# A change to a kernel

A Trainium2 kernel in raw Bass. Each change is traced through the code before it is run; then its result is given, and at the end why.

## The inputs

The reference program's inputs, by name, type and shape:

~~~text
L0_attn_x: float32 [4, 1024, 256]
L0_attn_wq: float32 [256, 256]
L0_attn_bq: float32 [256]
L0_attn_wk: float32 [256, 256]
L0_attn_bk: float32 [256]
L0_attn_wv: float32 [256, 256]
L0_attn_bv: float32 [256]
L0_attn_wo: float32 [256, 256]
L0_attn_bo: float32 [256]
L0_ffn_wqkv: float32 [2, 256, 1536]
L0_ffn_q_scale: float32 [2, 64]
L0_ffn_k_scale: float32 [2, 64]
L0_ffn_wo: float32 [2, 512, 256]
L0_ffn_ln_g: float32 [2, 256]
L0_ffn_ln_b: float32 [2, 256]
L0_ffn_w1: float32 [2, 256, 1364]
L0_ffn_b1: float32 [2, 1364]
L0_ffn_w2: float32 [2, 682, 256]
L0_ffn_b2: float32 [2, 256]
~~~

## The kernel

This version passes the check below. Parts that the changes do not touch are left out, as marked.

~~~python
import concourse.bass as bass
import numpy as np
from concourse import mybir
from contextlib import ExitStack
F32 = mybir.dt.float32
BF16 = mybir.dt.bfloat16
ALU = mybir.AluOpType
ACT = mybir.ActivationFunctionType
AX = mybir.AxisListType
P = 128
B, T, D = 4, 1024, 256
KD = D // P
NT = T // P
CH = 512
NC = T // CH
TC = CH // P
H1, HD1 = 16, 16
HG = 4
NG = H1 // HG
GF = HG * HD1
VW = 32
TERMS = ((0, 0), (0, 1), (0, 2), (1, 0), (1, 1), (2, 0))
STK = len(TERMS) * HD1
# ... lines 24 to 30 left out
    def __init__(self, sem, per, credit=0):
        self.sem, self.per, self.credit = sem, per, credit
    def of(self, iteration, item):
        return iteration * self.per + (item + 1 + self.credit)
def wait_apart(eng, passed, sem, value):
    eng.wait_ge(sem, value)
    eng.sem_inc(passed, 1)
def prepare(nc, x_all, ident, neg_half, passed, a):
    with ExitStack() as ctx:
        sb = lambda name, shape, dt=F32: ctx.enter_context(nc.sbuf_tensor(name, shape, dt))
        ps = lambda name, shape: ctx.enter_context(nc.psum_tensor(name, shape, F32))
        sem = lambda name: ctx.enter_context(nc.semaphore(name))
# ... lines 43 to 56 left out
        turned = [ps(f"turned{i}", [P, CH]) for i in range(2)]
        v_ps = [ps(f"v_ps{i}", [P, CH]) for i in range(2)]
        qk_ps = [ps(f"qk_ps{i}", [P, CH]) for i in range(2)]
# ... lines 60 to 83 left out
        def _(sp):
# ... lines 85 to 105 left out
            for b in range(B):
                for t in range(NT):
                    sp.wait_ge(v_copied.sem, v_copied.of(b, t))
                    sp.dma_start(a["v_scratch"][b * NG:(b + 1) * NG, :, t, :].rearrange("g p n -> p g n"),
                                 v_out[:, t % 2].rearrange("p (g h) w -> p g (h w)", g=NG)).then_inc(v_stored[t % 2], 16)
                    if t % 4 == 3:
                        if t == 3 and b + 2 < B:
                            load_x(b + 2)
                        for m in range(2 * KD):
# ... lines 115 to 117 left out
                            for half in range(2):
                                g = b * NG + (m % KD) * 2 + half
                                sp.dma_start(a["qk_scratch"][m // KD, g, :, :, c0:c0 + CH].rearrange("s f t -> f s t"),
                                             parts[half * GF:(half + 1) * GF, i % 4]).then_inc(parts_stored[i % 4], 16)
# ... lines 122 to 126 left out
        def _(dve):
# ... lines 128 to 178 left out
        def _(pool):
# ... lines 180 to 188 left out
                    pool.wait_ge(mid_ready.sem, mid_ready.of(b, i))
                    pool.tensor_tensor(parts[:, i % 4, 2, :], rest[:, i % 2, :], parts[:, i % 4, 1, :],
                                       ALU.subtract).then_inc(low_ready.sem, 1)
                for i in range(NI):
                    pool.wait_ge(high_ready.sem, high_ready.of(b, i))
                    pool.wait_ge(low_ready.sem, low_ready.of(b, i - 2))
                    pool.tensor_tensor(rest[:, i % 2, :], full[:, i % 2, :], parts[:, i % 4, 0, :],
                                       ALU.subtract).then_inc(rest_ready.sem, 1)
                    if i % 4 >= 1:
                        low(i - 1)
                    if i % 4 == 3:
                        low(i)
        @block.scalar
        def _(act):
            act.sem_inc(xn_t_ready.sem, xn_t_ready.credit)
            act.sem_inc(full_ready.sem, full_ready.credit)
            act.wait_ge(scaled_bias, 1)
            with act.Fori(0, B) as b:
                def copy_turned(t):
                    act.wait_ge(turned_ready.sem, turned_ready.of(b, t))
                    act.wait_ge(qk_ready.sem, qk_ready.of(b, (t // TC + 1) * 2 * KD - 1 - NI))
                    act.copy(xn_t[:, :, t * P:(t + 1) * P],
                             turned[t % 2][:, 0:D].rearrange("p (k t) -> p k t", k=KD)).then_inc(xn_t_ready.sem, 1)
                def copy_qk(i):
                    m = i % (2 * KD)
                    act.wait_ge(qk_ready.sem, qk_ready.of(b, i))
                    act.wait_ge(rest_ready.sem, rest_ready.of(b, i - 2))
                    act.activation(full[:, i % 2, :], qk_ps[i % 2][:, :], ACT.Identity, bias=b_qk[:, m:m + 1],
                                   scale=HD1 ** -0.5 if m < KD else 1.0).then_inc(full_ready.sem, 1)
                for c in range(NC):
                    for t in range(c * TC, (c + 1) * TC):
                        copy_turned(t)
                    for i in range(c * 2 * KD, (c + 1) * 2 * KD):
                        copy_qk(i)
        @block.tensor
        def _(pe):
            pe.sem_inc(turned_ready.sem, turned_ready.credit)
            pe.sem_inc(v_ready.sem, v_ready.credit)
            pe.sem_inc(qk_ready.sem, qk_ready.credit)
            pe.wait_ge(weights_in, 96)
            with pe.Fori(0, B) as b:
                def turn(t):
                    pe.wait_ge(xn_ready.sem, xn_ready.of(b, t))
                    pe.wait_ge(xn_t_ready.sem, xn_t_ready.of(b, t - 2))
                    for k in range(KD):
                        mm = pe.transpose(turned[t % 2][:, k * P:(k + 1) * P], xn[:, t % 2, k * P:(k + 1) * P], ident[:, :])
                    mm.then_inc(turned_ready.sem, 1)
                def project_v(t):
                    pe.wait_ge(xn_t_ready.sem, xn_t_ready.of(b, t))
                    pe.wait_ge(v_copied.sem, v_copied.of(b, t - 2))
                    for k in range(KD):
                        mm = pe.matmul(v_ps[t % 2][:, 0:D], xn_t[:, k, t * P:(t + 1) * P], w_v[:, k, :],
                                       start=k == 0, stop=k == KD - 1)
                    mm.then_inc(v_ready.sem, 1)
                def project_qk(c, m):
                    i = c * 2 * KD + m
                    pe.wait_ge(full_ready.sem, full_ready.of(b, i - 2))
                    for k in range(KD):
                        mm = pe.matmul(qk_ps[i % 2][:, :], w_qk[:, k, m * P:(m + 1) * P], xn_t[:, k, c * CH:(c + 1) * CH],
                                       start=k == 0, stop=k == KD - 1)
                    mm.then_inc(qk_ready.sem, 1)
                for c in range(NC):
                    turn(c * TC)
                    for t in range(c * TC + 1, (c + 1) * TC):
                        turn(t)
                        project_v(t - 1)
                    project_v((c + 1) * TC - 1)
                    for m in range(2 * KD):
                        project_qk(c, m)
SETS = [(c, kt) for c in range(NC) for kt in range((c + 1) * TC)]
NS = len(SETS)
DIAGONAL = [n for n, (c, kt) in enumerate(SETS) if kt >= c * TC]
def first_query(c, kt):
    return max(0, kt - c * TC) * P
PIECES = [(qt, k0, min(CH, (qt + 1) * P - k0)) for qt in range(NT) for k0 in range(0, (qt + 1) * P, CH)]
# ... lines 264 to 271 stand in the diff
        ps = lambda name: ctx.enter_context(nc.psum_tensor(name, [P, CH], F32))
        sem = lambda name: ctx.enter_context(nc.semaphore(name))
# ... lines 274 to 301 stand in the diff
        att_ready = count("att_ready", NC, 1)
        att_stored = [sem(f"att_stored{c}") for c in range(NC)]
        stack_in = [sem(f"stack_in{s}") for s in range(SLOTS)]
        shift_ones = sem("shift_ones")
        LOAD = 16 * (2 * len(TERMS) + 1)
        block = ctx.enter_context(nc.Block())
        def groups(eng, group, first):
            first((0, 0))
            group((0, 0), None, (0, 1))
            with eng.Fori(0, B - 1) as r:
                for s in range(1, SLOTS + 1):
                    at = lambda s: (r + s // SLOTS, s % SLOTS)
# ... lines 314 to 319 stand in the diff
        def _(sp):
            for c in range(NC):
                sp.sem_inc(att_stored[c], 16)
            def load(g):
                slot = g % SLOTS
                if g >= SLOTS:
                    sp.wait_ge(pv_done.sem, when(pv_done, (g // SLOTS - 1, slot), NS, NS - 1))
                for r, (qp, kp) in enumerate(TERMS):
                    for stack, which, part in ((q_stack, 0, qp), (k_stack, 1, kp)):
                        sp.dma_start(stack[r * HD1:(r + 1) * HD1, slot, :, :],
                                     a["qk_scratch"][which, g, part].rearrange("(h d) t -> d h t", d=HD1))\
                            .then_inc(stack_in[slot], 16)
                sp.dma_start(v_sb[:, slot], a["v_scratch"][g]).then_inc(stack_in[slot], 16)
            def store(g, c):
# ... lines 334 to 346 stand in the diff
        def _(pe):
            for c in (pv_done, shift_ready):
                pe.sem_inc(c.sem, c.credit)
# ... lines 350 to 384 stand in the diff
                q0 = first_query(c, kt)
                pe.wait_ge(exp_done.sem, when(exp_done, group, NS * HG, n * HG + HG - 1))
                if n in DIAGONAL:
                    pe.wait_ge(masked.sem, when(masked, group, len(DIAGONAL), DIAGONAL.index(n)))
                if kt == 0:
# ... lines 390 to 468 stand in the diff
        @block.vector
# ... lines 470 to 493 stand in the diff
                dve.wait_ge(ot_ready.sem, when(ot_ready, group, NC, c))
                dve.reciprocal(inv_sum[:, c], ot[:, :, :, HD1]).then_inc(summed.sem, 1)
                dve.wait_ge(summed.sem, when(summed, group, NC, c))
                dve.wait_ge(att_stored[c], (group[0] * SLOTS + group[1]) * 16 + 16)
                dve.tensor_tensor(att[:, c], ot[:, :, :, 0:HD1],
# ... lines 499 to 514 stand in the diff
            groups(dve, group_work, first)
        @block.gpsimd
        def _(pool):
            pool.memset(k_stack[STK:STK + SHIFT, :, :, :], 1.0).then_inc(shift_ones, 1)
            def group_work(group, previous, following):
# ... lines 520 to 526 stand in the diff
def project_causal(nc, x_all, ident, neg_half, passed, a):
    with ExitStack() as ctx:
        sb = lambda name, shape, dt=F32: ctx.enter_context(nc.sbuf_tensor(name, shape, dt))
        ps = lambda name: ctx.enter_context(nc.psum_tensor(name, [P, CH], F32))
        sem = lambda name: ctx.enter_context(nc.semaphore(name))
        count = lambda name, credit=0, per=NT: Count(sem(name), per, credit)
        w_o = sb("w_o", [P, KD, D])
        b_o = sb("b_o", [P, D])
        att = sb("att_in", [P, 4, NG, GF])
        att_t = sb("att_t", [P, 2, KD, P])
        x_bias = sb("x_bias", [P, 2, D])
        x1 = sb("x1", [P, 4, D])
        stats = sb("stats1", [P, 2, 6])
        mean_var = sb("mean_var1", [P, 4, 2])
        var_eps = sb("var_eps1", [P, 2])
        rstd = sb("rstd1", [P, 4])
        xn = sb("xn1", [P, 2, D])
        xn_t = sb("xn1_t", [P, NC, KD, CH])
        at_ps = [ps(f"at_ps{i}") for i in range(2)]
        y_ps = [ps(f"y_ps{i}") for i in range(2)]
        xt_ps = [ps(f"xt_ps{i}") for i in range(2)]
        weights_in = sem("w_o_in")
        att_in = [sem(f"att_in{i}") for i in range(4)]
        at_ready = count("at_ready", 4)
        att_t_ready = count("att_t_ready", 2)
        y_ready = count("y_ready", 2)
        x_bias_ready = count("x_bias_ready")
        x1_ready = count("x1_ready", 2)
        counted = count("counted1")
        averaged = count("averaged1")
        var_ready = count("var_ready1")
        rstd_ready = count("rstd_ready1")
        xn_ready = count("xn1_ready", 4)
        xt_ready = count("xt_ready", 2)
        xt_copied = count("xt_copied", 2)
        x1_stored = [sem(f"x1_stored{i}") for i in range(4)]
        xt_stored = [sem(f"xt_stored{i}") for i in range(NC)]
        block = ctx.enter_context(nc.Block())
        @block.sync
        def _(sp):
            sp.dma_start(w_o[:, :, :], a["wo"].rearrange("(k p) n -> p k n", p=P)).then_inc(weights_in, 16)
            sp.dma_start(b_o[:, :], a["bo"].partition_broadcast(P)).then_inc(weights_in, 16)
            for s in x1_stored + xt_stored:
                sp.sem_inc(s, 16)
            def load(i):
                b, t = i // NT, i % NT
                sp.wait_ge(at_ready.sem, at_ready.of(b, t - 4))
                sp.dma_start(att[:, t % 4], a["att_scratch"][b * NG:(b + 1) * NG, t * P:(t + 1) * P, :]
                             .rearrange("g p n -> p g n")).then_inc(att_in[t % 4], 16)
            for i in range(4):
                load(i)
            for i in range(B * NT):
                b, t = i // NT, i % NT
                sp.wait_ge(x1_ready.sem, x1_ready.of(b, t))
                sp.dma_start(a["x1_scratch"][b, t * P:(t + 1) * P, :], x1[:, t % 4]).then_inc(x1_stored[t % 4], 16)
                if i + 4 < B * NT:
                    load(i + 4)
                if t % TC == TC - 1:
                    c = t // TC
                    sp.wait_ge(xt_copied.sem, xt_copied.of(b, t))
                    sp.dma_start(a["xt_scratch"][b, :, :, c * CH:(c + 1) * CH].rearrange("k p t -> p k t"),
                                 xn_t[:, c]).then_inc(xt_stored[c], 16)
            for s in x1_stored:
                sp.wait_ge(s, 16 * (B * NT // 4 + 1))
            for s in xt_stored:
                sp.wait_ge(s, 16 * (B + 1))
        @block.tensor
        def _(pe):
            for c in (at_ready, y_ready, xt_ready):
                pe.sem_inc(c.sem, c.credit)
            pe.wait_ge(weights_in, 32)
            with pe.Fori(0, B) as b:
                def turn_att(t):
                    pe.wait_ge(att_in[t % 4], b * (16 * NT // 4) + 16 * (t // 4 + 1))
                    pe.wait_ge(att_t_ready.sem, att_t_ready.of(b, t - 2))
# ... lines 602 to 625 left out
        def _(act):
            for c in (att_t_ready, xt_copied):
                act.sem_inc(c.sem, c.credit)
            with act.Fori(0, B) as b:
                for s in range(NT + 3):
                    if s < NT:
                        act.wait_ge(at_ready.sem, at_ready.of(b, s))
                        act.wait_ge(y_ready.sem, y_ready.of(b, s - 2))
                        act.copy(att_t[:, s % 2], at_ps[s % 2][:, 0:D].rearrange("p (k t) -> p k t", k=KD))\
                           .then_inc(att_t_ready.sem, 1)
                    if s >= 3:
# ... lines 637 to 640 left out
                        act.copy(xn_t[:, c, :, (t % TC) * P:(t % TC + 1) * P],
                                 xt_ps[t % 2][:, 0:D].rearrange("p (k t) -> p k t", k=KD)).then_inc(xt_copied.sem, 1)
        @block.gpsimd
        def _(pool):
# ... lines 645 to 661 left out
        def _(dve):
# ... lines 663 to 685 left out
PAIRS = H2 // 2
PW = 2 * WIN
WPC = CH // WIN
UNITS = NT * PAIRS
GROUPS = UNITS // 2
# ... lines 691 to 697 left out
def layers(nc, ident, neg_half, passed, a):
    with ExitStack() as ctx:
        sb = lambda name, shape, dt=F32: ctx.enter_context(nc.sbuf_tensor(name, shape, dt))
        sem = lambda name: ctx.enter_context(nc.semaphore(name))
        count = lambda name, per, credit=0: Count(sem(name), per, credit)
        qkv_ps = ctx.enter_context(nc.psum_tensor("qkv_ps", [P, 3 * CH], F32))
        turn_ps, s0, s1, pt_ps, o_ps = [ctx.enter_context(nc.psum_tensor(n, [P, CH], F32))
                                        for n in ("turn_ps2", "s2_ps0", "s2_ps1", "pt_ps2", "o_ps2")]
        q_ps, v_ps, s_ps = qkv_ps[:, 0:2 * CH], qkv_ps[:, 2 * CH:3 * CH], (s0, s1)
        pair = ((s0, s1), (pt_ps, o_ps))
# ... lines 708 to 732 left out
        negmax = sb("negmax2", [P, 4, 2])
# ... lines 734 to 766 left out
        s_ready = count("s_ready2", UNITS, 8)
        s_masked = count("s_masked", 2 * UNITS, 4)
        exp_done = count("exp_done2", 2 * UNITS)
# ... lines 770 to 773 left out
        pv_done = count("pv_done2", GROUPS, 2)
        o_copied = count("o_copied2", NT, 1)
# ... lines 776 to 793 left out
        def _(sp):
            def load_qkv_weights(l):
                dmas = [(w_qkv[:, :, :], a["wqkv"][l].rearrange("(k p) n -> p k n", p=P))]
                half = HD2 // 2
                for j, name in ((0, "q_scale"), (2, "k_scale")):
                    dmas += [(head_scale[:, j, :], a[name][l].partition_broadcast(P)),
                             (head_scale[:, j + 1, 0:half], a[name][l, half:HD2].partition_broadcast(P)),
                             (head_scale[:, j + 1, half:HD2], a[name][l, 0:half].partition_broadcast(P))]
# ... lines 802 to 860 left out
        def _(pe):
            for c in (v_ready, turned, s_ready, pt_ready, pv_done, wo_ready):
                pe.sem_inc(c.sem, c.credit)
            pe.wait_ge(pads, 3)
            def project(it, w, part):
                if w == 0 and part == 0:
                    pe.wait_ge(qkv_go.sem, qkv_go.of(it, 0))
                if part < 2:
# ... lines 869 to 871 left out
                for k in range(KD):
                    mm = pe.matmul(qkv_ps[:, part * CH:(part + 1) * CH], x_in[:, k, w * P:(w + 1) * P],
                                   w_qkv[:, k, part * INNER:(part + 1) * INNER], start=k == 0, stop=k == KD - 1)
                if part == 1:
                    mm.then_inc(q_ready.sem, 1)
                if part == 2:
# ... lines 878 to 885 left out
            def attention(it):
                def scores(u):
# ... lines 888 to 892 left out
                    k0 = max(0, w - 1) * P
                    for h in range(2):
                        p, side = place(u, h)
                        r = slice(side * HD2, (side + 1) * HD2)
                        mm = pe.matmul(s_ps[u % 2][:, (h + 1) * PW - ((w + 1) * P - k0):(h + 1) * PW],
                                       q_t[r, w % 2, p, :], k_t[r, p, k0:(w + 1) * P], start=True, stop=True)
                    mm.then_inc(s_ready.sem, 1)
                def turn_probs(u):
# ... lines 901 to 905 left out
                    for h in range(2):
                        for kt in range(0 if w else 1, 2):
                            mm = pe.transpose(pt_ps[:, (h * 2 + kt) * P:(h * 2 + kt + 1) * P],
                                              p_sb[:, u % 4, h, kt * P:(kt + 1) * P], ident[:, :])
                    mm.then_inc(pt_ready.sem, 1)
                def values(g):
# ... lines 912 to 914 left out
                    if 2 * g % PAIRS == 0:
                        pe.wait_ge(o_copied.sem, o_copied.of(it, w - 1))
                    for h in range(2):
                        for kt in range(0 if w else 1, 2):
                            for u in (2 * g, 2 * g + 1):
                                p, side = place(u, h)
                                head = 2 * p + side
                                mm = pe.matmul(o_ps[side * HD2:(side + 1) * HD2, p * P:(p + 1) * P],
                                               v_sb[:, w - 1 + kt, head * HD2:(head + 1) * HD2],
                                               p_t[:, u % 4, h, kt, :], start=kt == (0 if w else 1), stop=kt == 1,
                                               tile_position=(0, side * HD2))
                    mm.then_inc(pv_done.sem, 1)
# ... lines 927 to 938 left out
            def feed_forward(it, more):
                def project_out(c, m):
# ... lines 941 to 945 left out
                    pe.wait_ge(o_copied.sem, o_copied.of(it, (c + 1) * WPC - 1))
# ... lines 947 to 965 left out
                def up(c, j):
# ... lines 967 to 970 left out
                    elif i == HT:
                        pe.wait_ge(hidden_ready.sem, hidden_ready.of(it, i - 1))
                    elif i == HT + 1:
                        pe.wait_ge(out_ready.sem, out_ready.of(it, KD - 1))
                    elif i > 1:
                        pe.wait_ge(hidden_ready.sem, hidden_ready.of(it, i - 2))
                    rows = P if j < HT - 1 else HL
                    for part in range(2):
                        f0 = part * HID + j * P
                        for k in range(KD):
                            mm = pe.matmul(up_pair(c, j)[part][0:rows, :], w_up[:, k, f0:f0 + rows], hn_t[:, c, k, :],
# ... lines 982 to 999 left out
                if more:
                    for part in range(3):
                        project(it + 1, 0, part)
                for j in range(2, HT):
                    up(0, j)
                if more:
                    for part in range(3):
                        project(it + 1, 1, part)
# ... lines 1008 to 1013 left out
                if more:
                    turn(it + 1, 0, 1)
                    for part in range(3):
                        project(it + 1, 2, part)
# ... lines 1018 to 1021 left out
            for w in range(AHEAD):
                for part in range(3):
                    project(0, w, part)
# ... lines 1025 to 1033 left out
        def _(act):
            for c in (squared, v_copied, turn_copied, pt_copied, o_copied):
# ... lines 1036 to 1040 left out
            def copy_v(it, w):
                act.wait_ge(v_ready.sem, v_ready.of(it, w))
                act.copy(v_sb[:, w, :], v_ps).then_inc(v_copied.sem, 1)
            def copy_turned(it, w, j):
                act.wait_ge(turned.sem, turned.of(it, 2 * w + j))
                if j == 0:
                    act.wait_ge(s_ready.sem, s_ready.of(it, (w - 1) * PAIRS - 1))
                dst = q_t[:, w % 2, :, :] if j == 0 else k_t[:, :, w * P:(w + 1) * P]
                act.copy(dst, turn_ps[:, :].rearrange("p (h t) -> p h t", h=PAIRS)).then_inc(turn_copied.sem, 1)
            def attention(it):
                def exponentials(u):
                    k0 = 0 if u // PAIRS else WIN
                    for h in range(2):
                        act.wait_ge(s_masked.sem, s_masked.of(it, 2 * u + h))
                        act.activation(p_sb[:, u % 4, h, k0:PW], p_sb[:, u % 4, h, k0:PW], ACT.Exp, scale=-1.0,
                                       bias=negmax[:, u % 4, h:h + 1],
                                       accum_out=total[:, u % 4, h:h + 1]).then_inc(exp_done.sem, 1)
                def copy_probs(u):
                    k0 = 0 if u // PAIRS else 1
                    act.wait_ge(pt_ready.sem, pt_ready.of(it, u))
                    act.wait_ge(pv_done.sem, pv_done.of(it, u // 2 - 2))
                    act.copy(p_t[:, u % 4, :, k0:2, :],
                             pt_ps[:, :].rearrange("p (h k t) -> p h k t", h=2, k=2)[:, :, k0:2, :])\
                       .then_inc(pt_copied.sem, 1)
                def copy_output(w):
                    act.wait_ge(pv_done.sem, pv_done.of(it, (w + 1) * PAIRS // 2 - 1))
                    if w == 0:
                        act.wait_ge(wo_ready.sem, wo_ready.of(it, -1))
                    act.copy(o_t[:, :, w * P:(w + 1) * P], o_ps[:, :].rearrange("p (h t) -> p h t", h=PAIRS))\
                       .then_inc(o_copied.sem, 1)
                for u in range(UNITS + 3):
# ... lines 1072 to 1074 left out
                    if u < UNITS:
                        exponentials(u)
# ... lines 1077 to 1131 left out
        def _(pool):
# ... lines 1133 to 1178 left out
            def feed_forward(it, more):
                for c in range(NC):
                    t = slice(c * TC, (c + 1) * TC)
# ... lines 1182 to 1194 left out
        def _(dve):
# ... lines 1196 to 1199 left out
            def sums(it, w):
                dve.wait_ge(squared.sem, squared.of(it, w))
                dve.wait_ge(clamped.sem, clamped.of(it, w - 1))
                dve.tensor_reduce(sum_sq[:, 0, :], heads(squares[:, :]), AX.X, ALU.add).then_inc(summed.sem, 1)
# ... lines 1204 to 1209 left out
            def times_sin(it, w):
# ... lines 1211 to 1214 left out
                half = HD2 // 2
                for j in range(2):
                    src = heads(qn[:, j * INNER:(j + 1) * INNER])
                    dst = heads(rot_s[:, j * INNER:(j + 1) * INNER])
                    for to in range(2):
                        o, i = slice(to * half, (to + 1) * half), slice((1 - to) * half, (2 - to) * half)
                        dve.tensor_tensor(dst[:, :, o], src[:, :, i], turn_by[:, w, 2 * j + 1, o].unsqueeze(1)
                                          .to_broadcast([P, H2, half]), ALU.mult).then_inc(sin_ready.sem, 1)
            def attention(it):
                def mask_scores(u):
                    k0 = 0 if u // PAIRS else WIN
                    for h in range(2):
                        if h == 0:
                            wait_apart(dve, passed, s_ready.sem, s_ready.of(it, u))
                            wait_apart(dve, passed, pt_ready.sem, pt_ready.of(it, u - 4))
                        dve.tensor_tensor_reduce(p_sb[:, u % 4, h, k0:PW], s_ps[u % 2][:, h * PW + k0:(h + 1) * PW],
                                                 band[:, k0:PW], 1.0, BIG, ALU.add, ALU.min,
                                                 negmax[:, u % 4, h:h + 1]).then_inc(s_masked.sem, 1)
                def invert_sums(u):
                    dve.wait_ge(exp_done.sem, exp_done.of(it, 2 * u + 1))
                    dve.reciprocal(inv_total[:, u % 4, :], total[:, u % 4, :]).then_inc(inv_sum.sem, 1)
                def scale_probs(u):
                    k0 = 0 if u // PAIRS else WIN
                    wait_apart(dve, passed, inv_sum.sem, inv_sum.of(it, u))
                    for h in range(2):
                        dve.tensor_scalar(p_sb[:, u % 4, h, k0:PW], p_sb[:, u % 4, h, k0:PW],
# ... lines 1241 to 1254 left out
            def feed_forward(it, more):
                def residual(c, m):
# ... lines 1257 to 1259 left out
                    s = slice(m + c * CH, m + (c + 1) * CH)
# ... lines 1261 to 1283 left out
                def output(c, m):
                    dve.wait_ge(down_ready.sem, down_ready.of(it, c * KD + m))
                    dve.wait_ge(out_stored[m], it * (16 * NC) + 16 * (c + 1))
                    s = slice(m + c * CH, m + (c + 1) * CH)
# ... lines 1288 to 1328 left out
def finish(nc, ident, a):
    with ExitStack() as ctx:
        sb = lambda name, shape, dt=F32: ctx.enter_context(nc.sbuf_tensor(name, shape, dt))
        sem = lambda name: ctx.enter_context(nc.semaphore(name))
# ... lines 1333 to 1342 left out
        def _(sp):
            for s in stored:
                sp.sem_inc(s, 16)
            def load(i):
                b, c = i // NC, i % NC
                if b:
                    sp.wait_ge(added.sem, added.of(b - 1, (c + 1) * TC - 1))
                sp.dma_start(y_t[:, c], a["xt_scratch"][b, :, :, c * CH:(c + 1) * CH].rearrange("k p t -> p k t"))\
                    .then_inc(loaded[c], 16)
                sp.dma_start(x1[:, c], a["x1_scratch"][b, c * CH:(c + 1) * CH, :].rearrange("(t p) d -> p t d", p=P))\
                    .then_inc(loaded[c], 16)
            for i in range(NC):
                load(i)
            for i in range(B * NC):
# ... lines 1357 to 1360 left out
                if i + NC < B * NC:
                    load(i + NC)
# ... lines 1363 to 1365 left out
        def _(pe):
# ... lines 1367 to 1377 left out
        def _(dve):
# ... lines 1379 to 1387 left out
def build(nc, a):
    with ExitStack() as ctx:
        sb = lambda name, shape, dt=F32: ctx.enter_context(nc.sbuf_tensor(name, shape, dt))
        ident = sb("ident", [P, P])
        ident_b = sb("ident_b", [P, P], BF16)
        causal_b = sb("causal_b", [P, P], BF16)
# ... lines 1394 to 1397 left out
        with nc.Block() as block:
            @block.gpsimd
            def _(pool):
                pool.memset(ident[:, :], 0.0).then_inc(zeroed, 1)
                pool.memset(ident_b[:, :], 0.0).then_inc(zeroed, 1)
                pool.memset(causal_b[:, :], 0.0).then_inc(zeroed, 1)
                pool.memset(neg_half[:, :], -0.5).then_inc(zeroed, 1)
                pool.wait_ge(zeroed, 4)
                for m in (ident, ident_b):
                    pool.affine_select(out=m[:, :], in_=m[:, :], compare_op=ALU.not_equal, fill=1.0, base=0,
                                       pattern=[[-1, P]], channel_multiplier=1).then_inc(drawn, 1)
                pool.affine_select(out=causal_b[:, :], in_=causal_b[:, :], compare_op=ALU.is_ge, fill=-1e30, base=0,
                                   pattern=[[-1, P]], channel_multiplier=1).then_inc(drawn, 1)
                pool.wait_ge(drawn, 3)
        with nc.sbuf_tensor("x_all", [P, B * NT, D], F32) as x_all:
            prepare(nc, x_all, ident, neg_half, passed, a)
            causal_attention(nc, ident, ident_b, causal_b, passed, a)
# ... lines 1415 to 1417 left out
def rotary_tables():
    f = np.float32
    half = np.arange(0, HD2, 2, dtype=f)
    inv_freq = (f(1.0) / f(10000.0) ** (half / f(HD2))).astype(f)
    t = np.arange(T, dtype=f)
    angle = t[:, None] * inv_freq[None, :]
    base = ((half + f(0.4 * HD2)) / f(1.4 * HD2)).astype(f)
# ... lines 1425 to 1435 left out
def kernel(**inputs):
# ... lines 1437 to 1440 left out
    arrays = {short: np.ascontiguousarray(inputs[name]) for short, name in _NAMES.items()}
    arrays["rotary"] = rotary_tables()
    a = {n: nc.dram_tensor(f"in_{n}", list(x.shape), mybir.dt.from_np(x.dtype), kind="ExternalInput").ap()
         for n, x in arrays.items()}
    scratch = {"v_scratch": ([B * NG, P, NT, HG * VW], F32), "qk_scratch": ([2, B * NG, 3, GF, T], BF16),
               "att_scratch": ([B * NG, T, GF], F32), "x1_scratch": ([B, T, D], F32), "xt_scratch": ([B, KD, P, T], F32)}
    for n, (shape, dt) in scratch.items():
# ... lines 1448 to 1450 left out
    r = run_bass_kernel_spmd(nc, [{f"in_{n}": x for n, x in arrays.items()}], core_ids=[0])
    return r.results[0]["out"]
~~~

## The check

Each version is built for the chip and then run in the instruction-level simulator with its race detector on. The run must end, and the outputs must be finite and agree with the reference within bounds. A version can fail by a data race, a semaphore race, a deadlock, NaN or inf, wrong values, a read of memory that it has not written, or a refusal by the build. The simulator fills memory that was never written with NaN and refuses most reads of bytes that still belong to an earlier tile.

## Change 1, to the kernel above

~~~diff
--- before.py
+++ after.py
@@ -264,8 +264,24 @@
 NP = len(PIECES)
 SHIFT = 2
 SLOTS = 4
-PIECES_AT = [5] * 8 + [4] * 2 + [0] * 2
-SHIFT_AT = {4: 0, 6: 1, 9: 2, 11: 3}
+HALF = HG // 2
+SR = SHIFT * HALF * NT
+def beside():
+    columns = [CH - first_query(*SETS[n]) for n in range(NS) for h in range(HG)]
+    pieces, shift, taken, upto, i = [], {}, 0, 0, 0
+    for at, cols in enumerate(columns):
+        upto += cols * 1.14
+        first = i
+        while i < NP * HG and taken < upto:
+            taken += PIECES[i % NP][2]
+            i += 1
+            if i == NP * HALF:
+                shift[at + 6] = 0
+            if i == NP * HG:
+                shift[min(at + 5, NS * HG - 1)] = 1
+        pieces.append(i - first)
+    return pieces, shift
+PIECES_AT, SHIFT_AT = beside()
 def causal_attention(nc, ident, ident_b, causal_b, passed, a):
     with ExitStack() as ctx:
         sb = lambda name, shape, dt=F32: ctx.enter_context(nc.sbuf_tensor(name, shape, dt))
@@ -274,28 +290,31 @@
         q_stack = sb("q_stack", [P, SLOTS, HG, T], BF16)
         k_stack = sb("k_stack", [P, SLOTS, HG, T], BF16)
         v_sb = sb("v_sb", [P, SLOTS, NT, HG * VW])
-        probs = sb("probs", [P, 2, HG, CH])
+        probs = sb("probs", [P, 3, HG, CH])
         piece_negmax = sb("piece_negmax", [P, HG, NP])
         negmax = sb("negmax", [P, HG, NT])
-        negmax_parts = sb("negmax_parts", [P, HG, NT, SHIFT], BF16)
+        negmax_parts = sb("negmax_parts", [P, 2, SHIFT, HALF, NT], BF16)
+        shift_sb = sb("shift_sb", [SR, 2, P], BF16)
         o_sb = sb("o_sb", [P, NC, CH])
         inv_sum = sb("inv_sum", [P, NC, TC, HG])
         att = sb("att", [P, NC, TC, HG, HD1])
         st_ps = [ps(f"st_ps{i}") for i in range(3)]
-        s_ps = [ps(f"s_ps{i}") for i in range(2)]
-        o_ps, ot_ps, shift_ps = ps("o_ps"), ps("ot_ps"), ps("shift_ps")
+        s_ps = [ps(f"s_ps{i}") for i in range(3)]
+        o_ps, ot_ps = ps("o_ps"), ps("ot_ps")
+        shift_ps = ot_ps
         def count(name, items, credit=0):
             return Count(sem(name), SLOTS * items, credit)
         st_ready = count("st_ready", NS * HG)
         exp_done = count("exp_done", NS * HG, 8)
         masked = count("masked", len(DIAGONAL))
-        pv_done = count("pv_done", NS, 2)
+        pv_done = count("pv_done", NS, 3)
         s_ready = count("s_ready", NP * HG)
-        piece_done = count("piece_done", NP * HG, 2)
-        joined = count("joined", 2 * HG)
-        parts_done = count("parts_done", 2 * HG)
-        shift_ready = count("shift_ready", HG * NC, HG * NC)
-        shift_done = count("shift_done", HG * NC, 1)
+        piece_done = count("piece_done", NP * HG, 3)
+        joined = count("joined", 2 * 2)
+        parts_done = count("parts_done", 2 * 2)
+        shift_ready = count("shift_ready", 2, 2)
+        shift_copied = count("shift_copied", 2)
+        shift_in = [sem(f"shift_in{i}") for i in range(2)]
         o_copied = count("o_copied", NC, 1)
         ot_ready = count("ot_ready", NC)
         summed = count("summed", NC)
@@ -314,6 +333,8 @@
                     group(at(s), at(s - 1), at(s + 1))
             for s in range(1, SLOTS):
                 group((B - 1, s), (B - 1, s - 1), (B - 1, s + 1) if s + 1 < SLOTS else None)
+        def shift_there(eng, group, half):
+            eng.wait_ge(shift_in[half], (group[0] * SLOTS + group[1]) * (16 * SHIFT) + 16 * SHIFT)
         def when(count, group, items, i):
             return count.of(group[0], group[1] * items + i)
         @block.sync
@@ -334,13 +355,26 @@
                 sp.wait_ge(att_ready.sem, when(att_ready, (g // SLOTS, g % SLOTS), NC, c))
                 sp.dma_start(a["att_scratch"][g, c * CH:(c + 1) * CH, :].rearrange("(t p) n -> p t n", p=P),
                              att[:, c].rearrange("p t h d -> p t (h d)")).then_inc(att_stored[c], 16)
+            def spread_shift(g, half):
+                sp.wait_ge(shift_copied.sem, when(shift_copied, (g // SLOTS, g % SLOTS), 2, half))
+                for part in range(SHIFT):
+                    sp.dma_start(q_stack[STK + part:STK + part + 1, g % SLOTS, half * HALF:(half + 1) * HALF, :],
+                                 shift_sb[part * HALF * NT:(part + 1) * HALF * NT, half, :]).then_inc(shift_in[half], 16)
             for g in range(SLOTS):
                 load(g)
+            spread_shift(0, 0)
+            spread_shift(0, 1)
             for g in range(B * NG):
+                if g >= 1:
+                    store(g - 1, 1)
+                    if g - 1 + SLOTS < B * NG:
+                        load(g - 1 + SLOTS)
+                if g + 1 < B * NG:
+                    spread_shift(g + 1, 0)
                 store(g, 0)
-                if g + SLOTS < B * NG:
-                    load(g + SLOTS)
-                store(g, 1)
+                if g + 1 < B * NG:
+                    spread_shift(g + 1, 1)
+            store(B * NG - 1, 1)
             for c in range(NC):
                 sp.wait_ge(att_stored[c], 16 * (B * NG + 1))
         @block.tensor
@@ -350,35 +384,29 @@
             pe.wait_ge(shift_ones, 1)
             def loaded(group):
                 pe.wait_ge(stack_in[group[1]], group[0] * LOAD + LOAD)
-            def score_pieces(group, items):
-                r, slot = group
-                for i in items:
-                    h, (qt, k0, kw) = i // NP, PIECES[i % NP]
-                    pe.wait_ge(piece_done.sem, when(piece_done, group, NP * HG, i - 2))
-                    last = k0 + kw == (qt + 1) * P
-                    mm = pe.matmul(s_ps[i % 2][:, 0:kw], q_stack[0:STK, slot, h, qt * P:(qt + 1) * P],
-                                   k_stack[0:STK, slot, h, k0:k0 + kw], start=True, stop=not last)
-                    if last:
-                        mm = pe.matmul(s_ps[i % 2][:, kw - P:kw], ident_b[:, :], causal_b[:, :], start=False, stop=True)
-                    mm.then_inc(s_ready.sem, 1)
-            def shift_rows(group, h, c):
-                pe.wait_ge(parts_done.sem, when(parts_done, group, 2 * HG, 2 * h + 1))
-                pe.wait_ge(shift_done.sem, when(shift_done, group, HG * NC, h * NC + c - 1))
-                for j in range(TC):
-                    mm = pe.matmul(shift_ps[STK:STK + SHIFT, j * P:(j + 1) * P], negmax_parts[:, h, c * TC + j, :],
-                                   ident_b[:, :], start=True, stop=True, tile_position=(0, STK))
-                mm.then_inc(shift_ready.sem, 1)
-            def shifted_scores(group, n):
-                r, slot = group
+            def score_piece(group, i):
+                slot, h, (qt, k0, kw) = group[1], i // NP, PIECES[i % NP]
+                pe.wait_ge(piece_done.sem, when(piece_done, group, NP * HG, i - 3))
+                last = k0 + kw == (qt + 1) * P
+                mm = pe.matmul(s_ps[i % 3][:, 0:kw], q_stack[0:STK, slot, h, qt * P:(qt + 1) * P],
+                               k_stack[0:STK, slot, h, k0:k0 + kw], start=True, stop=not last)
+                if last:
+                    mm = pe.matmul(s_ps[i % 3][:, kw - P:kw], ident_b[:, :], causal_b[:, :], start=False, stop=True)
+                mm.then_inc(s_ready.sem, 1)
+            def shift_rows(group, half):
+                pe.wait_ge(parts_done.sem, when(parts_done, group, 2 * 2, 2 * half + 1))
+                pe.matmul(shift_ps[0:SR, 0:P], negmax_parts[:, half].rearrange("p s h t -> p (s h t)"), ident_b[:, :],
+                          start=True, stop=True).then_inc(shift_ready.sem, 1)
+            def shifted_score(group, i):
+                slot, n, h = group[1], i // HG, i % HG
                 c, kt = SETS[n]
                 q0 = first_query(c, kt)
-                for h in range(HG):
-                    i = n * HG + h
-                    pe.wait_ge(exp_done.sem, when(exp_done, group, NS * HG, i - 3))
-                    pe.wait_ge(shift_done.sem, when(shift_done, group, HG * NC, h * NC + c))
-                    pe.matmul(st_ps[i % 3][:, q0:CH], k_stack[0:STK + SHIFT, slot, h, kt * P:(kt + 1) * P],
-                              q_stack[0:STK + SHIFT, slot, h, c * CH + q0:(c + 1) * CH],
-                              start=True, stop=True).then_inc(st_ready.sem, 1)
+                if n == 0 and h % HALF == 0:
+                    shift_there(pe, group, h // HALF)
+                pe.wait_ge(exp_done.sem, when(exp_done, group, NS * HG, i - 3))
+                pe.matmul(st_ps[i % 3][:, q0:CH], k_stack[0:STK + SHIFT, slot, h, kt * P:(kt + 1) * P],
+                          q_stack[0:STK + SHIFT, slot, h, c * CH + q0:(c + 1) * CH],
+                          start=True, stop=True).then_inc(st_ready.sem, 1)
             def add_values(group, n):
                 r, slot = group
                 c, kt = SETS[n]
@@ -390,79 +418,83 @@
                     pe.wait_ge(o_copied.sem, when(o_copied, group, NC, c - 1))
                 for h in range(HG):
                     mm = pe.matmul(o_ps[h * VW:(h + 1) * VW, q0:CH], v_sb[:, slot, kt, h * VW:(h + 1) * VW],
-                                   probs[:, n % 2, h, q0:CH], start=kt == 0, stop=kt == (c + 1) * TC - 1,
+                                   probs[:, n % 3, h, q0:CH], start=kt == 0, stop=kt == (c + 1) * TC - 1,
                                    tile_position=(0, h * VW))
                 mm.then_inc(pv_done.sem, 1)
             def turn_output(group, c):
                 pe.wait_ge(o_copied.sem, when(o_copied, group, NC, c))
-                pe.wait_ge(att_ready.sem, when(att_ready, group, NC, c - 1))
                 for j in range(TC):
                     mm = pe.transpose(ot_ps[:, j * P:(j + 1) * P], o_sb[:, c, j * P:(j + 1) * P], ident[:, :])
                 mm.then_inc(ot_ready.sem, 1)
             def first(group):
                 loaded(group)
-                score_pieces(group, range(NP * HG))
-                for h in range(HG):
-                    for c in range(NC):
-                        shift_rows(group, h, c)
+                for i in range(NP * HG):
+                    score_piece(group, i)
+                shift_rows(group, 0)
+                pe.wait_ge(shift_copied.sem, when(shift_copied, group, 2, 0))
+                shift_rows(group, 1)
             def group_work(group, previous, following):
                 if following:
                     loaded(following)
-                i = 0
-                for n in range(NS):
-                    shifted_scores(group, n)
+                piece = 0
+                for i in range(NS * HG):
+                    n = i // HG
+                    shifted_score(group, i)
                     if following:
-                        if n in SHIFT_AT:
-                            shift_rows(following, SHIFT_AT[n], 0)
-                        score_pieces(following, range(i, i + PIECES_AT[n]))
-                        i += PIECES_AT[n]
-                    if n >= 1:
-                        add_values(group, n - 1)
-                    elif previous:
-                        add_values(previous, NS - 1)
-                    if n == 2 and previous:
-                        turn_output(previous, 1)
-                    if n == 7:
-                        turn_output(group, 0)
-                    if following and n in SHIFT_AT:
-                        shift_rows(following, SHIFT_AT[n], 1)
+                        for _ in range(PIECES_AT[i]):
+                            score_piece(following, piece)
+                            piece += 1
+                        if i in SHIFT_AT:
+                            pe.wait_ge(att_ready.sem, when(att_ready, group, NC, SHIFT_AT[i] - 1))
+                            shift_rows(following, SHIFT_AT[i])
+                    if i % HG == HG - 1:
+                        if n >= 1:
+                            add_values(group, n - 1)
+                        elif previous:
+                            add_values(previous, NS - 1)
+                        if n == 2 and previous:
+                            pe.wait_ge(shift_copied.sem, when(shift_copied, group, 2, 1))
+                            turn_output(previous, 1)
+                        if n == 7:
+                            if following:
+                                pe.wait_ge(shift_copied.sem, when(shift_copied, following, 2, 0))
+                            else:
+                                pe.wait_ge(att_ready.sem, when(att_ready, group, NC, -1))
+                            turn_output(group, 0)
                 if not following:
                     add_values(group, NS - 1)
+                    pe.wait_ge(att_ready.sem, when(att_ready, group, NC, 0))
                     turn_output(group, 1)
             groups(pe, group_work, first)
         @block.scalar
         def _(act):
-            for c in (exp_done, shift_done, o_copied):
+            for c in (exp_done, o_copied):
                 act.sem_inc(c.sem, c.credit)
-            def copy_shift(group, h, c):
-                act.wait_ge(shift_ready.sem, when(shift_ready, group, HG * NC, h * NC + c))
-                act.copy(q_stack[STK:STK + SHIFT, group[1], h, c * CH:(c + 1) * CH],
-                         shift_ps[STK:STK + SHIFT, :]).then_inc(shift_done.sem, 1)
-            def exponentials(group, n):
-                c, kt = SETS[n]
-                q0 = first_query(c, kt)
-                act.wait_ge(pv_done.sem, when(pv_done, group, NS, n - 2))
-                for h in range(HG):
-                    i = n * HG + h
-                    act.wait_ge(st_ready.sem, when(st_ready, group, NS * HG, i))
-                    act.activation(probs[:, n % 2, h, q0:CH], st_ps[i % 3][:, q0:CH], ACT.Exp).then_inc(exp_done.sem, 1)
+            def copy_shift(group, half):
+                act.wait_ge(shift_ready.sem, when(shift_ready, group, 2, half))
+                act.copy(shift_sb[:, half, :], shift_ps[0:SR, 0:P]).then_inc(shift_copied.sem, 1)
+            def exponential(group, i):
+                n, h = i // HG, i % HG
+                q0 = first_query(*SETS[n])
+                if h == 0:
+                    act.wait_ge(pv_done.sem, when(pv_done, group, NS, n - 3))
+                act.wait_ge(st_ready.sem, when(st_ready, group, NS * HG, i))
+                act.activation(probs[:, n % 3, h, q0:CH], st_ps[i % 3][:, q0:CH], ACT.Exp).then_inc(exp_done.sem, 1)
             def copy_output(group, c):
                 act.wait_ge(pv_done.sem, when(pv_done, group, NS, (NS if c else TC) - 1))
                 act.copy(o_sb[:, c, :], o_ps[:, :]).then_inc(o_copied.sem, 1)
             def first(group):
-                for h in range(HG):
-                    for c in range(NC):
-                        copy_shift(group, h, c)
+                copy_shift(group, 0)
+                copy_shift(group, 1)
             def group_work(group, previous, following):
-                for n in range(NS):
-                    if n == 1 and previous:
+                for i in range(NS * HG):
+                    if i == HG + 1 and previous:
                         copy_output(previous, 1)
-                    if n == 5:
+                    if i == 5 * HG + 1:
                         copy_output(group, 0)
-                    exponentials(group, n)
-                    if following and n in SHIFT_AT:
-                        copy_shift(following, SHIFT_AT[n], 0)
-                        copy_shift(following, SHIFT_AT[n], 1)
+                    exponential(group, i)
+                    if following and i in SHIFT_AT:
+                        copy_shift(following, SHIFT_AT[i])
                 if not following:
                     copy_output(group, 1)
             groups(act, group_work, first)
@@ -470,24 +502,24 @@
         def _(dve):
             for c in (piece_done, att_ready):
                 dve.sem_inc(c.sem, c.credit)
-            def reduce_pieces(group, items):
-                for i in items:
-                    h, (qt, k0, kw) = i // NP, PIECES[i % NP]
-                    dve.wait_ge(s_ready.sem, when(s_ready, group, NP * HG, i))
-                    dve.tensor_reduce(piece_negmax[:, h, i % NP:i % NP + 1], s_ps[i % 2][:, 0:kw], AX.X, ALU.max,
-                                      negate=True).then_inc(piece_done.sem, 1)
-                    if i % NP == NP - 1:
-                        join(group, h)
-            def join(group, h):
-                dve.wait_ge(piece_done.sem, when(piece_done, group, NP * HG, (h + 1) * NP - 1))
+            def reduce_piece(group, i):
+                h, (qt, k0, kw) = i // NP, PIECES[i % NP]
+                dve.wait_ge(s_ready.sem, when(s_ready, group, NP * HG, i))
+                dve.tensor_reduce(piece_negmax[:, h, i % NP:i % NP + 1], s_ps[i % 3][:, 0:kw], AX.X, ALU.max,
+                                  negate=True).then_inc(piece_done.sem, 1)
+                if (i + 1) % (NP * HALF) == 0:
+                    join(group, h // HALF)
+            def join(group, half):
+                h = slice(half * HALF, (half + 1) * HALF)
+                dve.wait_ge(piece_done.sem, when(piece_done, group, NP * HG, (half + 1) * HALF * NP - 1))
                 dve.tensor_copy(negmax[:, h, 0:TC], piece_negmax[:, h, 0:TC]).then_inc(joined.sem, 1)
                 dve.tensor_tensor(negmax[:, h, TC:NT], piece_negmax[:, h, TC:NP:2], piece_negmax[:, h, TC + 1:NP:2],
                                   ALU.min).then_inc(joined.sem, 1)
-                dve.wait_ge(joined.sem, when(joined, group, 2 * HG, 2 * h + 1))
-                dve.wait_ge(shift_ready.sem, when(shift_ready, group, HG * NC, h * NC + NC - 1 - HG * NC))
-                dve.tensor_copy(negmax_parts[:, h, :, 0], negmax[:, h, :]).then_inc(parts_done.sem, 1)
-                dve.wait_ge(parts_done.sem, when(parts_done, group, 2 * HG, 2 * h))
-                dve.tensor_tensor(negmax_parts[:, h, :, 1], negmax[:, h, :], negmax_parts[:, h, :, 0],
+                dve.wait_ge(joined.sem, when(joined, group, 2 * 2, 2 * half + 1))
+                dve.wait_ge(shift_ready.sem, when(shift_ready, group, 2, half - 2))
+                dve.tensor_copy(negmax_parts[:, half, 0], negmax[:, h, :]).then_inc(parts_done.sem, 1)
+                dve.wait_ge(parts_done.sem, when(parts_done, group, 2 * 2, 2 * half))
+                dve.tensor_tensor(negmax_parts[:, half, 1], negmax[:, h, :], negmax_parts[:, half, 0],
                                   ALU.subtract).then_inc(parts_done.sem, 1)
             def normalise(group, c):
                 ot = ot_ps[:, :].rearrange("p (t h w) -> p t h w", t=TC, h=HG)
@@ -499,16 +531,18 @@
                                   inv_sum[:, c].unsqueeze(3).to_broadcast([P, TC, HG, HD1]),
                                   ALU.mult).then_inc(att_ready.sem, 1)
             def first(group):
-                reduce_pieces(group, range(NP * HG))
+                for i in range(NP * HG):
+                    reduce_piece(group, i)
             def group_work(group, previous, following):
-                i = 0
-                for n in range(NS):
+                piece = 0
+                for i in range(NS * HG):
                     if following:
-                        reduce_pieces(following, range(i, i + PIECES_AT[n]))
-                        i += PIECES_AT[n]
-                    if n == 2 and previous:
+                        for _ in range(PIECES_AT[i]):
+                            reduce_piece(following, piece)
+                            piece += 1
+                    if i == 2 * HG + HG - 1 and previous:
                         normalise(previous, 1)
-                    if n == 7:
+                    if i == 7 * HG + HG - 1:
                         normalise(group, 0)
                 if not following:
                     normalise(group, 1)
@@ -520,7 +554,7 @@
                 for n in DIAGONAL:
                     q0 = first_query(*SETS[n])
                     wait_apart(pool, passed, exp_done.sem, when(exp_done, group, NS * HG, n * HG + HG - 1))
-                    diagonal = probs[:, n % 2, :, q0:q0 + P]
+                    diagonal = probs[:, n % 3, :, q0:q0 + P]
                     pool.affine_select(out=diagonal, in_=diagonal, compare_op=ALU.is_ge, fill=0.0, base=0,
                                        pattern=[[0, HG], [1, P]], channel_multiplier=-1).then_inc(masked.sem, 1)
             groups(pool, group_work, lambda group: None)
~~~

### Trace

1. The diff, hunk by hunk.
 - Constants: `PIECES_AT`/`SHIFT_AT` now come from `beside()`, `PIECES_AT` with one entry per (set, head); `HALF = 2`, `SR = 2*2*8 = 32`.
 - Buffers: `probs` has three slots, `negmax_parts` is [P,2,2,2,8], `shift_sb` [32,2,128] is new, `s_ps` has three banks, and `shift_ps = ot_ps`.
 - Semaphores: new counts and credits; `shift_done` goes; `shift_copied` and `shift_in[2]` arrive.
 - Helper `shift_there`.
 - SP: `spread_shift` DMAs; stores and loads reordered.
 - PE: per-item pieces and scores, one transposing matmul per half, new waits around `ot_ps`.
 - ACT: `copy_shift` into `shift_sb`, per-item exponentials, slot `n % 3`.
 - DVE: joins per half, `i % 3`.
 - Pool: `n % 3`.

2. `beside()` by hand. Columns per item: i 0-3 512, 4-7 384, 8-11 256, 12-15 128, 16-35 512, 36-39 384, 40-43 256, 44-47 128. Pieces per head: 128, 256, 384, 512, 512, 128, 512, 256, 512, 384, 512, 512, which sum to 4608, so NP = 12. Piece 23 starts with taken 8704. The budget is 5836.8 after i=15 and 8755.2 after i=20, so it is taken at 20 and `shift[26] = 0`. Piece 47 starts at 17920; after i=36 the budget is 15744*1.14 = 17948, so it is taken at 36 and `shift[41] = 1`. All 48 pieces are issued, and each half is complete before its shift.

3. Space and banks. 3 `st_ps` + 3 `s_ps` + `o_ps` + `ot_ps` = 8 banks, exactly PSUM. In SBUF, `probs` grows 8 KiB to 24; the stacks take 64, `v_sb` 16, `x_all` 32 and `o_sb` 4 KiB. That is far below the limit.

4. Slot rotation. Is a ring position lost at group boundaries? 48 items mod 3 = 0, 48 pieces mod 3 = 0 and 12 sets mod 3 = 0. `piece_done` waits i-3 with credit 3: item 0 waits for 1, item 2 for 3. `pv_done` waits n-3 with credit 3. `exp_done` has credit 8 and waits i-3, so 6 for the first item; item 3 waits for 9, which is exp 0. All three rings hold.

5. The shift matmul. lhsT is [128,32] with columns (part, head, tile), rhs is `ident_b` [128,128], and the output is `shift_ps[0:32, 0:128]`, fp32 in one bank. Row part*16 + h*8 + t holds queries t*128..t*128+127. ACT copies it to bf16; values that were already bf16 stay exact. The DMA source is rows part*16..+16, read as h, t, query. Its destination is row 96+part, heads half*2..+2, T. Both sides have 2048 elements in the same order, and k_stack rows 96-97 are ones from the Pool memset, which PE awaits through `shift_ones`.

6. Could the DMA be refused? Source shape [16,128] meets destination [1,2,1024]. Counts match, each side takes partitions from dim 0 alone, dtypes are both bf16, and SP issues a plain copy. The Trainium skill (DMA: Bandwidth & Descriptors) bars casts on SP and later dims that step partitions; neither occurs. It does not say whether the builder demands equal shapes. This remains an open risk.

7. Join on DVE. `negmax[:, h, 0:TC]` takes pieces 0-3, and tiles 4-7 take the min of pieces 4,6,8,10 with 5,7,9,11, each [P,2,4]. The waits are `piece_done` at 24(half+1)-1 and `joined` at 2*half+1, then `shift_ready` at half-2 (values 1 and 2 against credit 2 for the first group). The subtract waits for `parts_done` 2*half before reading part 0. This orders the same-engine reads by semaphore.

8. Sharing of `ot_ps`, a middle group g. At i=11 PE waits for `shift_copied` (g,1) and transposes (g-1,1). At i=26 it waits for `att_ready` item -1, that is (g-1,1), before shift (g+1,0). At i=31 it waits for `shift_copied` (g+1,0) and transposes (g,0). At i=41 it waits for `att_ready` (g,0) and then writes shift (g+1,1). The next i=11 waits for that copy. Every write to the bank follows the last reader.

9. Ends of that chain. In `first`, half 1 follows `shift_copied` half 0. Group 0 has no turn at n=2; is its i=26 write ordered after ACT's read of half 1? The `att_ready` wait there is only the credit value 1. However, at i=2 PE ran `shift_there(…, 1)`, and that DMA was issued after `shift_copied` (0,1), so the read is ordered. The last group waits for `att_ready` -1 at n=7 and for item 0 before its final turn; its n=2 turn waits for its own half 1 copy.

10. `shift_sb` reuse. ACT overwrites half h for g+1 after `shift_ready`, which PE raises after `shift_there` of g at i=0 or 2. By then both DMAs have delivered 32 increments. The skill warns about two DMAs in flight sharing one semaphore. Here the wait is for the total of both, 32(g+1), and the next pair cannot start until PE passes it. No increment from a later group can fill the count.

11. `q_stack` rows 96-97. `spread_shift(g+1, …)` writes slot (g+1)%4, last read by group g-3. SP issued `load(g+1)` in loop g-2 after waiting for `pv_done` (g-3, 11). PE raises that after all of the group's scores, and MATMULs complete in program order, as the skill's TensorE page states. Rows 0-95 of this slot, read by the pieces, are disjoint.

12. SP order as a deadlock question. Loop g: store(g-1,1) is ready after i=11; load(g+3) needs `pv_done` (g-1,11), PE at i=3; spread(g+1,0) comes after ACT i=26, store(g,0) after i=31, spread(g+1,1) after i=41. Apart from load(g+3), whose event comes before that of store(g-1,1), this matches event order. The next group's i=0 and i=2 depend only on finished steps. `loaded(g+1)` uses loop g-2's load. `normalise(g,0)` needs store(g-1,0), from the previous loop; `normalise(g-1,1)` needs store(g-2,1), from the start of loop g-1.

13. ACT against PE. `copy_output(previous,1)` before exp 5 waits for PE i=3, whose score needs exp 0. `copy_output(group,0)` before exp 21 waits for add_values(3) at PE i=19, needing exp 16 for its score and exp 15 plus the mask for the values. PE i=23 needs `o_copied` 0 and exp 20, both earlier on ACT. At 26, ACT waits for PE's shift, whose inputs come from DVE at i=20. At 41 the chain is DVE i=31, then PE i=31, then ACT i=26. Exp n=3 needs add_values(0) at PE i=7, whose score needs exp 4. No cycle.

14. Masks. Pool edits `probs[:, n % 3]` after exp n*4+3; PE waits for `masked` before reading; ACT reuses the slot after `pv_done` n-3. Credits: ACT raises `exp_done` and `o_copied`, PE `pv_done` and `shift_ready`, DVE `piece_done` and `att_ready`; `shift_copied` has credit 0. All are supplied, and no printed line still names `shift_done`.

15. No fault was found. The riskiest access is the overwrite of `ot_ps` at i=26 of group 0, closed by `shift_there(pe, group, h // HALF)`. The remaining doubt is the unequal shapes of the spread DMA. The forecast is a pass.

Verdict before the run: it passes the check (chance of passing: 80 in 100).

### Result

The version passed the check.

## Why change 1 passed

A near version failed with a data race:

~~~text
PsumBankConflict: PSUM bank conflict (core 0): PE WRITE(ot_ps) and the earlier DVE READ(ot_ps) both use PSUM bank 7, partitions 0-31, and nothing orders them: the earlier instruction is DVE instruction #1150 and engine PE is only synchronized with DVE instructions through #1148.
Prior Instruction I-11058 : DVE TensorTensor wait:S[att_stored1]>=240 out=[dt.float32@att_set+256:[[512, 128], [1, 256]]] in=[dt.float32@ot_ps_set:[[512, 128], [32, 16], [1, 16]], dt.float32@inv_sum_set+16:[[32, 128], [1, 16], [0, 16]]] op=AluOpType.mult  update:S[att_ready]++1
[cut]
~~~

From that version to this one:

~~~diff
--- before.py
+++ after.py
@@ -459,4 +459,6 @@
                             if following:
                                 pe.wait_ge(shift_copied.sem, when(shift_copied, following, 2, 0))
+                            else:
+                                pe.wait_ge(att_ready.sem, when(att_ready, group, NC, -1))
                             turn_output(group, 0)
                 if not following:
~~~

`shift_ps = ot_ps` puts the shift matmul's output and the turned attention output in one PSUM bank. The change also takes the wait for `att_ready` item `c - 1` out of `turn_output`, so each caller must order its own overwrite.

With a following group, PE waits at i=26 through `when(att_ready, group, NC, SHIFT_AT[i] - 1)`. That is item -1, `normalise(previous, 1)`. The turn at i=31 then waits for `shift_copied`. The last group has no `following`, so it runs neither. Its only guard is the `else:` line `pe.wait_ge(att_ready.sem, when(att_ready, group, NC, -1))`.

The near version lacks exactly that line. Its message shows the DVE multiply with `S[att_stored1]>=240`. Since 14*16+16 = 240, this is group 14, chunk 1, the group before the last. The PE instruction is cut from the message; the write is likely `turn_output(group, 0)` of group 15.

The rule comes from the message: two engines' accesses to one bank and the same partitions must be ordered. The Trainium skill's page "PSUM — Partial Sum Buffer" likewise demands a guard by bank and quadrant. In the kernel before the change, `pe.wait_ge(att_ready.sem, when(att_ready, group, NC, c - 1))` inside `turn_output` protected every turn.

On a chip. No chip run of this version is shown, and a pass in the simulator leaves that open.

The trace in hindsight. The forecast was right. Steps 8 and 9 decided it: step 8 follows the shared bank through a middle group, and step 9 names the guard at the end, "The last group waits for att_ready -1 at n=7". Step 15 ranks the i=26 write of group 0 as riskiest; the near version's run broke at the last group instead, a place step 9 had closed only briefly. The pass settles step 6's open doubt for this build and simulator: the DMA from [16,128] to [1,2,1024] is accepted. That doubt had rested on unseen builder behaviour. The recount of 12 pieces per head, shifts at items 26 and 41, the ring waits and the SP order agrees with the code.

To carry over. When two uses are merged into one PSUM bank and a wait moves from a helper to its callers, check each caller's branch, above all the last group's, where the block holding the usual wait is skipped.
